# A change to a kernel

A Trainium2 kernel in raw Bass. Each change is traced through the code before it is run; then its result is given, and at the end why.

## The inputs

From the reference program:

~~~python
kernel_name = 'mk_seq_postln_d1_jaxref_r4_01a5a1'
~~~

The reference program's inputs, by name, type and shape:

~~~text
L0_attn_x: float32 [8, 512, 256]
L0_attn_Wkqv: float32 [4, 256, 768]
L0_attn_Wm1: float32 [4, 256, 512]
L0_attn_bm1: float32 [4, 512]
L0_attn_Wm2: float32 [4, 256, 256]
L0_attn_bm2: float32 [4, 256]
L0_attn_gn_g: float32 [4, 256]
L0_attn_gn_b: float32 [4, 256]
L0_attn_Wf1: float32 [4, 256, 512]
L0_attn_bf1: float32 [4, 512]
L0_attn_Wf2: float32 [4, 512, 256]
L0_attn_bf2: float32 [4, 256]
L0_attn_ln_g: float32 [4, 256]
L0_attn_ln_b: float32 [4, 256]
L0_ffn_Wr: float32 [256, 8]
L0_ffn_br: float32 [8]
L0_ffn_W1: float32 [8, 256, 1024]
L0_ffn_b1: float32 [8, 1024]
L0_ffn_W2: float32 [8, 1024, 256]
L0_ffn_b2: float32 [8, 256]
~~~

## The kernel

This version passes the check below. Parts that the changes do not touch are left out, as marked.

~~~python
from contextlib import ExitStack
import concourse.bass as bass
from concourse import mybir
F32 = mybir.dt.float32
F32R = mybir.dt.float32r
ALU = mybir.AluOpType
ACT = mybir.ActivationFunctionType
AX = mybir.AxisListType
P = 128
EPS = 1e-5
NITER = 25
THRESH = 1e-9
DMA = 16
def f32(ap):
    return ap.bitcast(F32)
def hold(eng, held):
    eng.sem_inc(held, 1)
class Step:
    def __init__(self, it, base, layer):
        self.it, self.base, self.layer = it, base, layer
def retention_layers(nc, x, Wkqv, Wm1, bm1, Wm2, bm2, gn_g, gn_b, Wf1, bf1, Wf2, bf2,
                     ln_g, ln_b, score_floor, h_store, folded):
    B, S, D = x.shape
    L = Wkqv.shape[0]
    DC = D // P
    TB = S // P
    MC = Wm1.shape[2] // P
    FC = Wf1.shape[2] // P
    SLOTS = 2
    A_, B_ = 0, 1
    PAIRS = B // SLOTS
    STEPS = L * PAIRS
    U = 4
    LC = 2 * MC + 4 * DC
    assert (DC, TB, MC, FC, U) == (2, 4, 4, 4, 4)
# ... lines 36 to 44 left out
    with ExitStack() as ctx:
        def sb(name, shape, dt=F32):
            return ctx.enter_context(nc.sbuf_tensor(name, shape, dt))
        def sem(name):
            return ctx.enter_context(nc.semaphore(name))
        def sems(name):
            return [sem(f"{name}{s}") for s in range(SLOTS)]
        ident = sb("ident", [P, P])
        ones_r = sb("ones_r", [P, P], F32R)
        mean_w = sb("mean_w", [P, P])
        neg_half = sb("neg_half", [P, TB])
        floor = sb("floor", [P, S])
# ... lines 57 to 64 left out
        def split_tiles(name, shape):
            return [[sb(f"{name}_{n}{s}", shape, F32R) for n in ("hi", "lo")] for s in range(SLOTS)]
        lc = slot_tiles("lc", [P, LC])
        lnv = slot_tiles("lnv", [P, 2 * D])
        lc_bm1, lc_bm2, lc_gg = ([c[:, a:b] for c in lc] for a, b in ((0, 4), (4, 6), (6, 8)))
# ... lines 70 to 73 left out
        hT_sp = split_tiles("hT", [P, DC, S])
        tu_sp = split_tiles("tu", [P, DC, S])
        ry_sp = split_tiles("ry", [P, DC, S])
        pf_sp = split_tiles("pf", [P, FC, S])
# ... lines 78 to 83 stand in the diff
        gsm = slot_tiles("gsm", [P, 12])
        zstat = slot_tiles("zstat", [P, TB, 6])
# ... lines 86 to 88 left out
        raw_m1 = h_out[B_][:, :, :].rearrange("p k d -> p (k d)").rearrange("p (c n) -> p c n", c=DC)
        w_t = tmp[B_][:, 0:3, :]
# ... lines 91 to 97 stand in the diff
        ident_zero, ident_ready, pool_consts = sem("ident_zero"), sem("ident_ready"), sem("pool_consts")
        const_psum, const_ready = sem("const_psum"), sem("const_ready")
        qkv_loaded, raw_loaded = sem("qkv_loaded"), sem("raw_loaded")
        wt_psum, wt_ready = sem("wt_psum"), sem("wt_ready")
        fold_psum, fold_out, fold_stored = sem("fold_psum"), sem("fold_out"), sem("fold_stored")
        w_hi, w_lo = ({m: sem(f"{m}_{n}") for m in SPANS} for n in ("hi", "lo"))
        lc_ready, lnv_loaded = sems("lc_ready"), sems("lnv_loaded")
        h_loaded, h_stored = sems("h_loaded"), sems("h_stored")
        h_hi, h_lo = sems("h_hi"), sems("h_lo")
# ... lines 107 to 115 stand in the diff
        f1_psum, f_ready, f_hi, f_lo = sems("f1_psum"), sems("f_ready"), sems("f_hi"), sems("f_lo")
        f2_psum, z_ready = sems("f2_psum"), sems("z_ready")
        zT_psum, z_kept, h_new = sems("zT_psum"), sems("z_kept"), sems("h_new")
        g_var, g_rstd, z_var, z_rstd = sems("g_var"), sems("g_rstd"), sems("z_var"), sems("z_rstd")
# ... lines 120 to 125 stand in the diff
                if isinstance(it, int):
                    return Step(it, it * U, layer)
                return Step(it, eng.snap(it * U), layer)
            def within(l):
                with eng.Fori(1, PAIRS) as p:
                    it = eng.snap(l * PAIRS + p)
                    body(at(it, l), at(eng.snap(it - 1), l), False)
            first(at(0, 0))
            within(0)
            with eng.Fori(1, L) as l:
                it = eng.snap(l * PAIRS)
                body(at(it, l), at(eng.snap(it - 1), eng.snap(l - 1)), True)
# ... lines 138 to 140 left out
        def _(sp):
            def chunks(w):
                return w.rearrange("(c p) n -> p c n", p=P)
            def load_fold_operands(l):
                if l:
                    sp.wait_ge(fold_psum, 3 * l)
                for i, dst in enumerate(raw_kqv):
                    sp.dma_start(dst.rearrange("p (c n) -> p c n", c=DC),
                                 chunks(Wkqv[l][:, i * D:(i + 1) * D])).then_inc(qkv_loaded, DMA)
                sp.dma_start(raw_m1, chunks(Wm1[l])).then_inc(qkv_loaded, DMA)
            def store_fold(l):
                sp.wait_ge(fold_out, 3 * l + 3)
                sp.dma_start(folded[l], raw[:, 0:FOLD]).then_inc(fold_stored, DMA)
            def load_plain_weights(l):
                for name, w in (("m2", Wm2), ("f1", Wf1), ("f2", Wf2)):
                    c = w.shape[1] // P
                    sp.dma_start(raw[:, SPANS[name]].rearrange("p (c n) -> p c n", c=c), chunks(w[l])).then_inc(raw_loaded, DMA)
            def next_weights(l):
                for name in SPANS:
                    sp.wait_ge(w_lo[name], l)
                sp.dma_start(raw[:, 0:FOLD], folded[l]).then_inc(raw_loaded, DMA)
                load_plain_weights(l)
            def load_lnv(s, l):
                sp.dma_start(lnv[s][:, 0:D], ln_g[bass.ds(l, 1), :].to_broadcast([P, D])).then_inc(lnv_loaded[s], DMA)
                sp.dma_start(lnv[s][:, D:2 * D], ln_b[bass.ds(l, 1), :].to_broadcast([P, D])).then_inc(lnv_loaded[s], DMA)
            def load_x(s, it):
                if not (isinstance(it, int) and it == 0):
                    sp.wait_ge(hT_psum[s], it * U)
                    sp.wait_ge(h_lo[s], it * U)
                sp.dma_start(h_in[s][:, :, :], x_v[it, s]).then_inc(h_loaded[s], DMA)
            def load_h(s, it):
                sp.wait_ge(hT_psum[s], it * U)
                sp.wait_ge(h_lo[s], it * U)
                sp.wait_ge(h_stored[s], (it - PAIRS + 2) * DMA)
                sp.dma_start(h_in[s][:, :, :], h_v[it, s]).then_inc(h_loaded[s], DMA)
            def store_h(s, it):
                sp.wait_ge(h_new[s], it * U + 2 * U)
                sp.dma_start(h_v[it + PAIRS, s], h_out[s][:, :, :]).then_inc(h_stored[s], DMA)
# ... lines 179 to 190 left out
            sp.dma_start(floor[:, :], score_floor).then_inc(consts_loaded, DMA)
# ... lines 192 to 199 left out
            sp.wait_ge(fold_stored, (L - 1) * DMA)
# ... lines 201 to 219 left out
        def _(pool):
# ... lines 221 to 224 left out
            nc.gpsimd.memset(f32(ones_r[:, :]), 1.0).then_inc(pool_consts, 1)
            nc.gpsimd.memset(neg_half[:, :], -0.5).then_inc(pool_consts, 1)
            nc.gpsimd.memset(mean_w[:, :], 1.0 / (P * DC)).then_inc(pool_consts, 1)
            pool.wait_ge(pool_consts, 3)
            def low_half(lo, full, hi, done, n):
                nc.gpsimd.tensor_tensor(out=lo, in0=full, in1=f32(hi), op=ALU.subtract).then_inc(done, n)
# ... lines 231 to 236 left out
            def mask_scores(s, at, blocks):
                for b in blocks:
                    pool.wait_ge(p_lo[s], at.base + b + 1)
                    hold(pool, pool_held)
# ... lines 241 to 246 left out
            def rstd_group(s, at):
                pool.wait_ge(g_var[s], at.base + U)
                nc.gpsimd.tensor_tensor(out=gsm[s][:, 5:6], in0=gsm[s][:, 5:6], in1=neg_half[:, 0:1], op=ALU.pow).then_inc(g_rstd[s], U)
# ... lines 250 to 257 stand in the diff
                if seam:
                    split_weight("qk", now.layer)
                split_h(A_, now)
                if seam:
                    split_weight("vm", now.layer)
                mask_scores(A_, now, (0,))
# ... lines 264 to 275 stand in the diff
                if seam:
# ... lines 277 to 293 stand in the diff
        def _(act):
            for s in range(SLOTS):
                act.sem_inc(z_kept[s], U)
            row = 0
            for l in range(L):
                for c in (bm1, bm2, gn_g, gn_b, bf1, bf2):
# ... lines 300 to 305 stand in the diff
                for i in range(3):
                    act.wait_ge(wt_psum, 3 * l + i + 1)
                    nc.scalar.activation(w_t[:, i, :], bank(B_, i), ACT.Copy).then_inc(wt_ready, 1)
# ... lines 309 to 313 left out
                for i, r in enumerate((3, 0, 1)):
                    act.wait_ge(fold_psum, 3 * l + i + 1)
                    nc.scalar.activation(raw[:, i * S:(i + 1) * S], bank(B_, r), ACT.Copy).then_inc(fold_out, 1)
            def high_weight(name, l):
                nc.scalar.activation(w_full[0][:, SPANS[name]], raw[:, SPANS[name]], ACT.Copy).then_inc(w_hi[name], 1)
            def next_high_weight(name, l, used, at):
# ... lines 320 to 325 stand in the diff
                    nc.scalar.activation(hT_sp[s][0][:, c, :], bank(s, 2 + c), ACT.Copy).then_inc(hT_hi[s], 2)
            def high_h(s, at):
                act.wait_ge(h_loaded[s], at.it * DMA + DMA)
                nc.scalar.activation(h_sp[s][0][:, :, :], h_in[s][:, :, :], ACT.Copy).then_inc(h_hi[s], U)
            def high_t(s, at):
                for c in range(DC):
                    act.wait_ge(t_psum[s], at.base + 2 * c + 2)
                    nc.scalar.activation(tu_sp[s][0][:, c, :], bank(s, 2 + c), ACT.Copy).then_inc(t_hi[s], 2)
            def high_p(s, at, blocks):
                for b in blocks:
                    act.wait_ge(s_psum[s], at.base + b + 1)
# ... lines 337 to 348 stand in the diff
                nc.scalar.activation(tu_sp[s][0][:, c, :], tmp[s][:, c, :], ACT.Copy).then_inc(u_hi[s], 2)
            def high_y(s, at):
                for c in range(DC):
                    act.wait_ge(y_ready[s], at.base + 2 * c + 2)
                    nc.scalar.activation(ry_sp[s][0][:, c, :], y[s][:, c, :], ACT.Copy).then_inc(y_hi[s], 2)
            def gelu(s, at, c):
                act.wait_ge(f1_psum[s], at.base + c + 1)
                nc.scalar.activation(tmp[s][:, c, :], bank(s, c), ACT.Gelu, bias=lc_bf1[s][:, c:c + 1]).then_inc(f_ready[s], 1)
            def high_f(s, at, c):
                act.wait_ge(f_ready[s], at.base + c + 1)
                nc.scalar.activation(pf_sp[s][0][:, c, :], tmp[s][:, c, :], ACT.Copy).then_inc(f_hi[s], 1)
# ... lines 360 to 364 left out
            def keep_z(s, at):
                act.wait_ge(h_new[s], at.base + U)
                for i in range(2):
                    act.wait_ge(zT_psum[s], at.base + 2 * i + 2)
                    nc.scalar.activation(z[s][:, 2 * i:2 * i + 2, :].rearrange("p k d -> p (k d)"), bank(s, i),
                                         ACT.Copy).then_inc(z_kept[s], 2)
            def body(now, before, seam):
# ... lines 372 to 374 left out
                if before:
                    gate(B_, before, 0)
                    high_h(A_, now)
# ... lines 378 to 383 stand in the diff
                high_t(A_, now)
                if seam:
                    next_high_weight("vm", now.layer, m_psum[B_], before)
# ... lines 387 to 390 left out
                high_p(A_, now, range(TB))
                if seam:
# ... lines 393 to 407 stand in the diff
                high_h(B_, now)
                if seam:
# ... lines 410 to 413 left out
                high_p(B_, now, range(TB - 1))
                high_y(A_, now)
# ... lines 416 to 421 stand in the diff
                act.wait_ge(fold_out, 3)
                for name in SPANS:
# ... lines 424 to 426 left out
                body(now, None, False)
            def tail(last):
# ... lines 429 to 434 stand in the diff
                high_f(B_, last, FC - 1)
# ... lines 436 to 442 stand in the diff
                dve.sem_inc(h_new[s], U)
            dve.wait_ge(const_ready, 1)
            def landed(ins, done, value):
                ins.then_inc(done, 1)
                dve.wait_ge(done, value)
            def sub_hi(lo, full, hi, done, n):
                nc.vector.tensor_tensor(out=lo, in0=full, in1=f32(hi), op=ALU.subtract).then_inc(done, n)
            def next_constants(s, l):
                nc.vector.tensor_copy(lc[s][:, :], const_cols[:, bass.ds(l * LC, LC)]).then_inc(lc_ready[s], 1)
            def low_hT(s, at):
# ... lines 453 to 462 stand in the diff
                    sub_hi(pf_sp[s][1][:, b, LO[b]:S], score_bank(s, b)[:, LO[b]:S], pf_sp[s][0][:, b, LO[b]:S], p_lo[s], 1)
# ... lines 464 to 470 stand in the diff
            def low_y(s, at):
# ... lines 472 to 494 stand in the diff
            def groupnorm_in(s, at):
                sq, mom, rstd, gain, off0, off = group_parts(s)
# ... lines 497 to 503 stand in the diff
                    ins = nc.vector.bn_aggr(gmv[s][:, c, :], gstat[s][:, c, :])
                landed(ins, gn_done[s], base + 2)
                landed(nc.vector.tensor_tensor(out=gin[s][:, 0:2], in0=gmv[s][:, :, 0], in1=lc_bm2[s], op=ALU.add), gn_done[s], base + 3)
                landed(nc.vector.tensor_tensor(out=sq, in0=gin[s][:, 0:2], in1=gin[s][:, 0:2], op=ALU.mult), gn_done[s], base + 4)
                nc.vector.scalar_tensor_tensor(out=gin[s][:, 2:4], in0=sq, scalar=EPS, in1=gmv[s][:, :, 1],
                                               op0=ALU.add, op1=ALU.add).then_inc(gn_in[s], U)
            def groupnorm_var(s, at):
# ... lines 511 to 517 stand in the diff
            def groupnorm_out(s, at):
                sq, mom, rstd, gain, off0, off = group_parts(s)
# ... lines 520 to 534 stand in the diff
            def residual(s, at, c):
                dve.wait_ge(f2_psum[s], at.base + 2 * c + 2)
                nc.vector.scalar_tensor_tensor(
                    out=y[s][:, c, :], in0=bank(s, c), scalar=lc_bf2[s][:, c:c + 1], in1=y[s][:, c, :],
                    op0=ALU.add, op1=ALU.add).then_inc(z_ready[s], 2)
            def layernorm_var(s, at):
                base = at.it * LN_CHAIN
                dve.wait_ge(z_kept[s], at.base + 2 * U)
                for k in range(TB):
                    ins = nc.vector.bn_stats(zstat[s][:, k, :], z[s][:, k, :])
                landed(ins, ln_done[s], base + 1)
                hold(dve, dve_held)
                for k in range(TB):
                    ins = nc.vector.bn_aggr(zmv[s][:, k, :], zstat[s][:, k, :])
                landed(ins, ln_done[s], base + 2)
                nc.vector.tensor_scalar(zr[s][:, :], zmv[s][:, :, 1], EPS, None, ALU.add).then_inc(z_var[s], U)
            def layernorm_out(s, at):
                dve.wait_ge(lnv_loaded[s], at.layer * (2 * DMA) + 2 * DMA)
                for k in range(TB):
                    ins = nc.vector.scalar_tensor_tensor(out=z[s][:, k, :], in0=z[s][:, k, :], scalar=zmv[s][:, k, 0:1],
                                                         in1=lnv[s][:, 0:D], op0=ALU.subtract, op1=ALU.mult)
                ins.then_inc(z_scaled[s], U)
                dve.wait_ge(z_scaled[s], at.base + U)
                dve.wait_ge(h_stored[s], at.it * DMA + DMA)
                dve.wait_ge(z_rstd[s], at.base + U)
                for k in range(TB):
                    ins = nc.vector.scalar_tensor_tensor(out=h_out[s][:, k, :], in0=z[s][:, k, :], scalar=zr[s][:, k:k + 1],
                                                         in1=lnv[s][:, D:2 * D], op0=ALU.mult, op1=ALU.add)
                ins.then_inc(h_new[s], U)
            def body(now, before, seam):
# ... lines 565 to 567 left out
                if seam:
                    dve.wait_ge(z_ready[A_], before.base + U)
                    hold(dve, dve_held)
# ... lines 571 to 582 stand in the diff
                    groupnorm_var(B_, before)
                low_p(A_, now, (1, 2, 3))
# ... lines 585 to 600 stand in the diff
                    residual(B_, before, 1)
                if seam:
                    dve.wait_ge(z_ready[B_], before.base + U)
# ... lines 604 to 620 stand in the diff
                    dve.wait_ge(lc_ready[s], 1)
                body(now, None, False)
# ... lines 623 to 637 stand in the diff
                layernorm_out(B_, last)
            run_steps(dve, first, body, tail)
        @block.tensor
        def _(pe):
            def mm3(out, w, x, first, last):
                nc.tensor.matmul(out, w[0], x[0], start=first, stop=False, skip_group_check=True)
                nc.tensor.matmul(out, w[0], x[1], start=False, stop=False, skip_group_check=True)
                return nc.tensor.matmul(out, w[1], x[0], start=False, stop=last, skip_group_check=True)
            def both(pair, *index):
                return [t[index] for t in pair]
            ALL = slice(None)
            def cols(n):
                return slice(n * P, (n + 1) * P)
            pe.wait_ge(ident_ready, 1)
            pe.wait_ge(pool_consts, 3)
            pe.wait_ge(consts_loaded, (6 * L + 1) * DMA)
            nc.tensor.transpose(bank(A_, 0)[:, 0:L * LC], const_rows[:, :], ident[0:L * LC, 0:L * LC]).then_inc(const_psum, 1)
            def fold(l):
                pe.wait_ge(qkv_loaded, 4 * DMA * (l + 1))
                if l:
                    pe.wait_ge(fold_out, 3 * l)
# ... lines 659 to 677 left out
            def transpose_h(s, at):
                pe.wait_ge(h_loaded[s], at.it * DMA + DMA)
# ... lines 680 to 691 left out
            def scores(s, at, blocks):
                for b in blocks:
# ... lines 694 to 696 left out
                    for k in range(DC):
                        pe.wait_ge(t_lo[s], at.base + 2 * k + 2)
# ... lines 699 to 701 left out
            def retain(s, at):
                def weighted_h(b):
                    q = slice(LO[b], S)
                    for c in range(DC):
# ... lines 706 to 708 left out
                        if b == TB - 1:
                            ins.then_inc(r_psum[s], 2)
# ... lines 711 to 713 left out
                for b in range(TB):
                    q = slice(LO[b], S)
                    pe.wait_ge(p_masked[s], at.base + max(b, 2) + 1)
                    for half in range(2):
                        ins = nc.tensor.matmul(bank(s, 0)[:, q], ones_r[:, :], pf_sp[s][half][:, b, q],
                                               start=b == 0 and half == 0, stop=b == TB - 1 and half == 1,
                                               skip_group_check=True)
                ins.then_inc(rowsum_psum[s], U)
                weighted_h(2)
                weighted_h(3)
            def gated_projection(s, at):
# ... lines 725 to 730 stand in the diff
                    ins.then_inc(m_psum[s], 1)
            def out_projection(s, at):
                w = weight("m2", DC)
                pe.wait_ge(w_lo["m2"], at.layer + 1)
# ... lines 735 to 745 stand in the diff
                pe.wait_ge(w_lo["f1"], at.layer + 1)
                for n in range(FC):
                    for k in range(DC):
                        pe.wait_ge(y_lo[s], at.base + 2 * k + 2)
                        ins = mm3(bank(s, n), both(w, ALL, k, cols(n)), both(ry_sp[s], ALL, k), k == 0, k == DC - 1)
                    ins.then_inc(f1_psum[s], 1)
            def down_projection(s, at, c):
                w = weight("f2", FC)
                pe.wait_ge(w_lo["f2"], at.layer + 1)
                for k in range(FC):
                    pe.wait_ge(f_lo[s], at.base + k + 1)
                    ins = mm3(bank(s, c), both(w, ALL, k, cols(c)), both(pf_sp[s], ALL, k), k == 0, k == FC - 1)
# ... lines 758 to 766 left out
            def body(now, before, seam):
# ... lines 768 to 779 left out
                if before:
                    group_moments(B_, before)
# ... lines 782 to 786 left out
                    fold(3)
                gated_projection(A_, now)
                if before:
                    down_projection(B_, before, 0)
                transpose_h(B_, now)
                if before:
# ... lines 793 to 801 stand in the diff
                for c in range(DC):
# ... lines 803 to 806 left out
            def tail(last):
# ... lines 808 to 810 left out
                group_moments(B_, last)
                up_projection(B_, last)
                for c in range(DC):
                    down_projection(B_, last, c)
                transpose_z(B_, last)
            run_steps(pe, first, body, tail)
def expert_mixture(nc, x, h_last, Wr, br, W1, b1, W2, b2, out):
    E, D, F = W1.shape
    B, S, _ = x.shape
    DC, FC, TB = D // P, F // P, S // P
    NB = B * TB
# ... lines 822 to 827 left out
    h_v = h_last.rearrange("i s (k p) d -> (i s) p k d", p=P)
    out_v = out.rearrange("t (k p) d -> t p k d", p=P)
    w1_v = W1.rearrange("e (c p) f -> e p c f", p=P)
    w2_v = W2.rearrange("e (c p) d -> e p c d", p=P)
    with ExitStack() as ctx:
        def sb(name, shape, dt=F32):
            return ctx.enter_context(nc.sbuf_tensor(name, shape, dt))
        def sem(name):
            return ctx.enter_context(nc.semaphore(name))
# ... lines 837 to 863 left out
        neg_half = sb("m_neg_half", [P, TB])
# ... lines 865 to 867 left out
        ps = ctx.enter_context(nc.psum_tensor("m_ps", [P, 8, 512], F32))
# ... lines 869 to 877 left out
        consts_loaded, ident_zero, ident_ready = sem("m_consts"), sem("m_ident_zero"), sem("m_ident_ready")
        b1_psum, b1_ready = sem("b1_psum"), sem("b1_ready")
        xh_loaded = [sem("xh_loaded_even"), sem("xh_loaded_odd")]
        x1_ready, x1_kept = sem("x1_ready"), sem("x1_kept")
        xT_psum, xT_full, xT_split, logits = sem("xT_psum"), sem("xT_full"), sem("xT_split"), sem("logits")
        raw_loaded, b2_loaded = sem("m_raw_loaded"), [sem("b2_loaded_even"), sem("b2_loaded_odd")]
        w_high, w1_split, w2_split = sem("w_high"), sem("w1_split"), sem("w2_split")
        hid_psum, hid_relu, hid_split, hid_used = sem("hid_psum"), sem("hid_relu"), sem("hid_split"), sem("hid_used")
        b2_added, out_added = sem("b2_added"), sem("out_added")
        y_ready, y_stored = sem("out_ready"), sem("out_stored")
        m_var, m_rstd = sem("m_var"), sem("m_rstd")
        dve_done, dve_held = sem("m_dve_done"), sem("m_dve_held")
        act_held, pool_held = sem("m_act_held"), sem("m_pool_held")
        block = ctx.enter_context(nc.Block())
        @block.sync
        def _(sp):
            def load_tile(t, parity):
                sp.dma_start(acc[:, bass.ds(t * TB, TB), :], x_v[t]).then_inc(xh_loaded[parity], DMA)
                sp.dma_start(xh[:, bass.ds(t * TB, TB), :], h_v[t]).then_inc(xh_loaded[parity], DMA)
            def load_weights(e):
                sp.dma_start(raw1[:, :].rearrange("p (c f) -> p c f", c=DC), w1_v[e]).then_inc(raw_loaded, DMA)
                sp.dma_start(raw2[:, :].rearrange("p (c d) -> p c d", c=FC), w2_v[e]).then_inc(raw_loaded, DMA)
            def load_bias(e, parity):
                sp.dma_start(b2_bc[:, parity, :], b2[bass.ds(e, 1), :].to_broadcast([P, D])).then_inc(b2_loaded[parity], DMA)
# ... lines 902 to 931 left out
        def _(pool):
# ... lines 933 to 938 left out
            nc.gpsimd.memset(neg_half[:, :], -0.5).then_inc(ident_zero, 1)
            pool.wait_ge(ident_zero, 2)
            def rstd_tokens(n, parity):
                pool.wait_ge(m_var, n + 1)
                nc.gpsimd.tensor_tensor(out=rstd[parity][:, :], in0=rstd[parity][:, :], in1=neg_half[:, :],
                                        op=ALU.pow).then_inc(m_rstd, 1)
            def split_x1(t, parity):
# ... lines 946 to 948 left out
                nc.gpsimd.tensor_tensor(out=lo, in0=x1Tf[parity][:, :, :], in1=f32(hi), op=ALU.subtract).then_inc(xT_split, 1)
# ... lines 950 to 958 left out
            def split_chunk(chunk, j):
                pool.wait_ge(hid_relu, chunk + j + 1 + RING)
                nc.gpsimd.tensor_tensor(out=hid[1][:, j % RING, :], in0=act32[:, j % FULL, :], in1=f32(hid[0][:, j % RING, :]),
                                        op=ALU.subtract).then_inc(hid_split, 1)
# ... lines 963 to 978 left out
        def _(act):
# ... lines 980 to 983 left out
            nc.scalar.activation(b1_cols[:, :], b1_bank[:, 0:E * FC], ACT.Copy).then_inc(b1_ready, 1)
# ... lines 985 to 1019 left out
        def _(dve):
# ... lines 1021 to 1023 left out
            def landed(ins, base=0):
                count[0] += 1
                ins.then_inc(dve_done, 1)
                dve.wait_ge(dve_done, base + count[0])
# ... lines 1028 to 1138 left out
            done = fixed + count[0]
# ... lines 1140 to 1145 left out
        def _(pe):
            def mm3(out, w, x, first, last):
                nc.tensor.matmul(out, w[0], x[0], start=first, stop=False, skip_group_check=True)
                nc.tensor.matmul(out, w[0], x[1], start=False, stop=False, skip_group_check=True)
                return nc.tensor.matmul(out, w[1], x[0], start=False, stop=last, skip_group_check=True)
            def cols(n):
                return slice(n * P, (n + 1) * P)
# ... lines 1153 to 1157 left out
            nc.tensor.transpose(b1_bank[:, 0:E * FC], b1_rows[:, :], ident[0:E * FC, 0:E * FC]).then_inc(b1_psum, 1)
# ... lines 1159 to 1185 left out
            pe.wait_ge(dve_done, B * 3 + 1)
# ... lines 1187 to 1227 left out
def build(nc, x, Wkqv, Wm1, bm1, Wm2, bm2, gn_g, gn_b, Wf1, bf1, Wf2, bf2, ln_g, ln_b,
          Wr, br, W1, b1, W2, b2, score_floor, out):
    B, S, D = x.shape
    L = Wkqv.shape[0]
    pairs = B // 2
    h_store = nc.dram_tensor("h_store", ((L + 1) * pairs, 2, S, D), F32, kind="Internal").ap()
    folded = nc.dram_tensor("folded", (L, P, 6 * D), F32, kind="Internal").ap()
    retention_layers(nc, x, Wkqv, Wm1, bm1, Wm2, bm2, gn_g, gn_b, Wf1, bf1, Wf2, bf2, ln_g, ln_b,
                     score_floor, h_store, folded)
    expert_mixture(nc, x, h_store[L * pairs:, :, :, :], Wr, br, W1, b1, W2, b2, out)
_INS = ["L0_attn_x", "L0_attn_Wkqv", "L0_attn_Wm1", "L0_attn_bm1", "L0_attn_Wm2", "L0_attn_bm2",
        "L0_attn_gn_g", "L0_attn_gn_b", "L0_attn_Wf1", "L0_attn_bf1", "L0_attn_Wf2", "L0_attn_bf2",
        "L0_attn_ln_g", "L0_attn_ln_b", "L0_ffn_Wr", "L0_ffn_br", "L0_ffn_W1", "L0_ffn_b1", "L0_ffn_W2", "L0_ffn_b2"]
def kernel(**inputs):
    import numpy as np
# ... lines 1243 to 1245 left out
    B, S, D = arrays["in_L0_attn_x"].shape
# ... lines 1247 to 1254 left out
~~~

## The check

Each version is built for the chip and then run in the instruction-level simulator with its race detector on. The run must end, and the outputs must be finite and agree with the reference within bounds. A version can fail by a data race, a semaphore race, a deadlock, NaN or inf, wrong values, a read of memory that it has not written, or a refusal by the build. The simulator fills memory that was never written with NaN and refuses most reads of bytes that still belong to an earlier tile.

## Change 1, to the kernel above

~~~diff
--- before.py
+++ after.py
@@ -78,6 +78,8 @@
         tmp = slot_tiles("tmp", [P, 4, S])
         y = slot_tiles("y", [P, DC, S])
         z = slot_tiles("z", [P, TB, D])
+        inv = [t[:, 0, :] for t in y]
+        warm = sb("warm", [P, 1])
         gstat = slot_tiles("gstat", [P, DC, 6])
         gmv = slot_tiles("gmv", [P, DC, 2])
         gin = slot_tiles("gin", [P, 2 * DC])
@@ -91,7 +93,7 @@
         ps = ctx.enter_context(nc.psum_tensor("ps", [P, 8, 512], F32))
         def bank(s, r):
             return ps[:, 4 * s + r, :]
-        GATE, VALUE = (1, 2), (0, 3)
+        GATE, VALUE, OUT, MOMENTS = (1, 3), (2, 0), (1, 2), 3
         def score_bank(s, b):
             return bank(s, (2 + b) % 4)
         consts_loaded = sem("consts_loaded")
@@ -107,9 +109,10 @@
         hT_psum, hT_hi, hT_lo = sems("hT_psum"), sems("hT_hi"), sems("hT_lo")
         t_psum, t_hi, t_lo = sems("t_psum"), sems("t_hi"), sems("t_lo")
         s_psum, p_hi, p_lo, p_masked = sems("s_psum"), sems("p_hi"), sems("p_lo"), sems("p_masked")
-        rowsum_psum, r_psum, r_scaled = sems("rowsum_psum"), sems("r_psum"), sems("r_scaled")
+        rowsum_psum, r_psum = sems("rowsum_psum"), sems("r_psum")
         r_hi, r_lo = sems("r_hi"), sems("r_lo")
-        m_psum, gate_ready, u_ready = sems("m_psum"), sems("gate_ready"), sems("u_ready")
+        m_psum, gate_scaled, value_scaled = sems("m_psum"), sems("gate_scaled"), sems("value_scaled")
+        gate_ready, u_ready = sems("gate_ready"), sems("u_ready")
         u_hi, u_lo = sems("u_hi"), sems("u_lo")
         m2_psum, gn_in, gn_psum = sems("m2_psum"), sems("gn_in"), sems("gn_psum")
         y_ready, y_hi, y_lo = sems("y_ready"), sems("y_hi"), sems("y_lo")
@@ -120,6 +123,7 @@
         z_scaled = sems("z_scaled")
         scale_done, gn_done, ln_done = sems("scale_done"), sems("gn_done"), sems("ln_done")
         dve_held, pool_held = sem("dve_held"), sem("pool_held")
+        table_warm = sem("table_warm")
         block = ctx.enter_context(nc.Block())
         def run_steps(eng, first, body, tail):
             def at(it, layer):
@@ -250,8 +254,8 @@
             def rstd_tokens(s, at):
                 pool.wait_ge(z_var[s], at.base + U)
                 nc.gpsimd.tensor_tensor(out=zr[s][:, :], in0=zr[s][:, :], in1=neg_half[:, :], op=ALU.pow).then_inc(z_rstd[s], U)
-            def split_f(s, at):
-                for c in range(FC):
+            def split_f(s, at, chunks):
+                for c in chunks:
                     pool.wait_ge(f_hi[s], at.base + c + 1)
                     low_half(pf_sp[s][1][:, c, :], tmp[s][:, c, :], pf_sp[s][0][:, c, :], f_lo[s], 1)
             def body(now, before, seam):
@@ -264,12 +268,11 @@
                 if before:
                     rstd_group(B_, before)
                 mask_scores(A_, now, (1, 2, 3))
-                if before:
-                    rstd_tokens(A_, before)
                 if seam:
                     split_weight("m2", now.layer)
                 if before:
-                    split_f(B_, before)
+                    split_f(B_, before, range(FC))
+                    rstd_tokens(A_, before)
                 if seam:
                     split_weight("f1", now.layer)
                 split_h(B_, now)
@@ -277,17 +280,18 @@
                     split_weight("f2", now.layer)
                 rstd_group(A_, now)
                 mask_scores(B_, now, range(TB))
-                split_f(A_, now)
+                split_f(A_, now, (0,))
                 if before:
                     rstd_tokens(B_, before)
+                split_f(A_, now, (1, 2, 3))
             def first(now):
                 for name in SPANS:
                     split_weight(name, 0)
                 body(now, None, False)
             def tail(last):
+                rstd_group(B_, last)
                 rstd_tokens(A_, last)
-                rstd_group(B_, last)
-                split_f(B_, last)
+                split_f(B_, last, range(FC))
                 rstd_tokens(B_, last)
             run_steps(pool, first, body, tail)
         @block.scalar
@@ -300,6 +304,7 @@
                     n = c.shape[1] // P
                     act.dma_start(const_rows[row:row + n, :], c[l].rearrange("(n p) -> n p", p=P)).then_inc(consts_loaded, DMA)
                     row += n
+            act.wait_ge(pool_consts, 3)
             act.wait_ge(const_psum, 1)
             nc.scalar.activation(const_cols[:, :], bank(A_, 0)[:, 0:L * LC], ACT.Copy).then_inc(const_ready, 1)
             def empty_fold(l):
@@ -320,6 +325,8 @@
                 act.wait_ge(used, at.base + U)
                 act.wait_ge(raw_loaded, l * (4 * DMA) + 3 * DMA)
                 high_weight(name, l)
+            def load_table(func):
+                nc.scalar.activation(warm[:, :], neg_half[:, 0:1], func)
             def high_hT(s, at):
                 for c in range(DC):
                     act.wait_ge(hT_psum[s], at.base + 2 * c + 2)
@@ -337,12 +344,12 @@
                     nc.scalar.activation(pf_sp[s][0][:, b, LO[b]:S], score_bank(s, b)[:, LO[b]:S], ACT.Copy).then_inc(p_hi[s], 1)
             def high_r(s, at):
                 for c in range(DC):
-                    act.wait_ge(r_scaled[s], at.base + 2 * c + 2)
-                    nc.scalar.activation(ry_sp[s][0][:, c, :], tmp[s][:, c, :], ACT.Copy).then_inc(r_hi[s], 2)
+                    act.wait_ge(r_psum[s], at.base + 2 * c + 2)
+                    nc.scalar.activation(ry_sp[s][0][:, c, :], bank(s, 2 + c), ACT.Copy).then_inc(r_hi[s], 2)
             def gate(s, at, c):
                 act.wait_ge(lc_ready[s], at.layer + 1)
-                act.wait_ge(m_psum[s], at.base + 2 * c + 1)
-                nc.scalar.activation(tmp[s][:, 2 + c, :], bank(s, GATE[c]), ACT.Silu,
+                act.wait_ge(gate_scaled[s], at.base + 2 * c + 2)
+                nc.scalar.activation(tmp[s][:, 2 + c, :], tmp[s][:, 2 + c, :], ACT.Silu,
                                      bias=lc_bm1[s][:, DC + c:DC + c + 1]).then_inc(gate_ready[s], 2)
             def high_u(s, at, c):
                 act.wait_ge(u_ready[s], at.base + 2 * c + 2)
@@ -378,6 +385,7 @@
                     high_u(B_, before, 0)
                     gate(B_, before, 1)
                     high_u(B_, before, 1)
+                    load_table(ACT.Gelu)
                 else:
                     high_h(A_, now)
                     empty_fold(1)
@@ -393,15 +401,17 @@
                     next_high_weight("m2", now.layer, m2_psum[B_], before)
                 if before:
                     high_y(B_, before)
+                    high_r(A_, now)
                     hidden(B_, before)
+                    high_f(B_, before, FC - 1)
                 else:
+                    high_r(A_, now)
                     empty_fold(3)
-                high_r(A_, now)
-                if before:
-                    high_f(B_, before, FC - 1)
+                load_table(ACT.Silu)
                 for c in range(DC):
                     gate(A_, now, c)
                     high_u(A_, now, c)
+                load_table(ACT.Gelu)
                 if seam:
                     next_high_weight("f1", now.layer, f1_psum[B_], before)
                 high_hT(B_, now)
@@ -416,6 +426,7 @@
                 high_p(B_, now, (TB - 1,))
                 hidden(A_, now)
                 high_f(A_, now, FC - 1)
+                load_table(ACT.Silu)
                 high_r(B_, now)
             def first(now):
                 empty_fold(0)
@@ -429,6 +440,7 @@
                 for c in range(DC):
                     gate(B_, last, c)
                     high_u(B_, last, c)
+                load_table(ACT.Gelu)
                 keep_z(A_, last)
                 high_y(B_, last)
                 hidden(B_, last)
@@ -436,7 +448,7 @@
                 keep_z(B_, last)
             assert L == 4
             run_steps(act, first, body, tail)
-        SCALE_CHAIN, GN_CHAIN, LN_CHAIN = 3, 9, 2
+        SCALE_CHAIN, GN_CHAIN, LN_CHAIN = 3, 10, 2
         @block.vector
         def _(dve):
             for s in range(SLOTS):
@@ -453,10 +465,9 @@
                 for c in range(DC):
                     dve.wait_ge(hT_hi[s], at.base + 2 * c + 2)
                     sub_hi(hT_sp[s][1][:, c, :], bank(s, 2 + c), hT_sp[s][0][:, c, :], hT_lo[s], 2)
-            def low_t(s, at):
-                for c in range(DC):
-                    dve.wait_ge(t_hi[s], at.base + 2 * c + 2)
-                    sub_hi(tu_sp[s][1][:, c, :], bank(s, 2 + c), tu_sp[s][0][:, c, :], t_lo[s], 2)
+            def low_t(s, at, c):
+                dve.wait_ge(t_hi[s], at.base + 2 * c + 2)
+                sub_hi(tu_sp[s][1][:, c, :], bank(s, 2 + c), tu_sp[s][0][:, c, :], t_lo[s], 2)
             def low_p(s, at, blocks):
                 for b in blocks:
                     dve.wait_ge(p_hi[s], at.base + b + 1)
@@ -464,7 +475,7 @@
             def low_r(s, at):
                 for c in range(DC):
                     dve.wait_ge(r_hi[s], at.base + 2 * c + 2)
-                    sub_hi(ry_sp[s][1][:, c, :], tmp[s][:, c, :], ry_sp[s][0][:, c, :], r_lo[s], 2)
+                    sub_hi(ry_sp[s][1][:, c, :], bank(s, 2 + c), ry_sp[s][0][:, c, :], r_lo[s], 2)
             def low_u(s, at, c):
                 dve.wait_ge(u_hi[s], at.base + 2 * c + 2)
                 sub_hi(tu_sp[s][1][:, c, :], tmp[s][:, c, :], tu_sp[s][0][:, c, :], u_lo[s], 2)
@@ -472,23 +483,35 @@
                 for c in range(DC):
                     dve.wait_ge(y_hi[s], at.base + 2 * c + 2)
                     sub_hi(ry_sp[s][1][:, c, :], y[s][:, c, :], ry_sp[s][0][:, c, :], y_lo[s], 2)
-            def scale_r(s, at):
+            def divisor(s, at):
                 base = at.it * SCALE_CHAIN
                 dve.wait_ge(rowsum_psum[s], at.base + U)
-                landed(nc.vector.tensor_tensor(out=tmp[s][:, 3, :], in0=bank(s, 0), in1=floor[:, :], op=ALU.max), scale_done[s], base + 1)
-                landed(nc.vector.scalar_tensor_tensor(out=tmp[s][:, 2, :], in0=bank(s, 0), scalar=-1.0, in1=tmp[s][:, 3, :],
-                                                      op0=ALU.mult, op1=ALU.max), scale_done[s], base + 2)
-                landed(nc.vector.reciprocal(tmp[s][:, 3, :], tmp[s][:, 2, :]), scale_done[s], base + 3)
-                for c in range(DC):
-                    dve.wait_ge(r_psum[s], at.base + 2 * c + 2)
-                    nc.vector.tensor_tensor(out=tmp[s][:, c, :], in0=bank(s, 2 + c), in1=tmp[s][:, 3, :],
-                                            op=ALU.mult).then_inc(r_scaled[s], 2)
+                landed(nc.vector.tensor_tensor(out=y[s][:, 1, :], in0=bank(s, 0), in1=floor[:, :], op=ALU.max), scale_done[s], base + 1)
+                nc.vector.scalar_tensor_tensor(out=y[s][:, 1, :], in0=bank(s, 0), scalar=-1.0, in1=y[s][:, 1, :],
+                                               op0=ALU.mult, op1=ALU.max).then_inc(scale_done[s], 1)
+            def invert(s, at):
+                base = at.it * SCALE_CHAIN
+                dve.wait_ge(scale_done[s], base + 2)
+                nc.vector.reciprocal(inv[s], y[s][:, 1, :]).then_inc(scale_done[s], 1)
+            def scaled(s, at, c, banks, out, which, done):
+                dve.wait_ge(m_psum[s], at.base + 2 * c + which)
+                dve.wait_ge(scale_done[s], at.it * SCALE_CHAIN + SCALE_CHAIN)
+                nc.vector.tensor_tensor(out=tmp[s][:, out + c, :], in0=bank(s, banks[c]), in1=inv[s], op=ALU.mult).then_inc(done[s], 2)
             def gated(s, at, c):
-                dve.wait_ge(m_psum[s], at.base + 2 * c + 2)
+                dve.wait_ge(value_scaled[s], at.base + 2 * c + 2)
                 dve.wait_ge(gate_ready[s], at.base + 2 * c + 2)
                 nc.vector.scalar_tensor_tensor(
-                    out=tmp[s][:, c, :], in0=bank(s, VALUE[c]), scalar=lc_bm1[s][:, c:c + 1],
+                    out=tmp[s][:, c, :], in0=tmp[s][:, c, :], scalar=lc_bm1[s][:, c:c + 1],
                     in1=tmp[s][:, 2 + c, :], op0=ALU.add, op1=ALU.mult).then_inc(u_ready[s], 2)
+            def gated_products(s, at):
+                scaled(s, at, 0, GATE, 2, 1, gate_scaled)
+                scaled(s, at, 0, VALUE, 0, 2, value_scaled)
+                gated(s, at, 0)
+                scaled(s, at, 1, GATE, 2, 1, gate_scaled)
+                low_u(s, at, 0)
+                scaled(s, at, 1, VALUE, 0, 2, value_scaled)
+                gated(s, at, 1)
+                low_u(s, at, 1)
             def group_parts(s):
                 sq, mom, rstd = gsm[s][:, 0:2], gsm[s][:, 2:4], gsm[s][:, 5:6]
                 return sq, mom, rstd, gsm[s][:, 6:8], gsm[s][:, 8:10], gsm[s][:, 10:12]
@@ -497,7 +520,7 @@
                 base = at.it * GN_CHAIN
                 for c in range(DC):
                     dve.wait_ge(m2_psum[s], at.base + 2 * c + 2)
-                    ins = nc.vector.bn_stats(gstat[s][:, c, :], bank(s, c))
+                    ins = nc.vector.bn_stats(gstat[s][:, c, :], bank(s, OUT[c]))
                 landed(ins, gn_done[s], base + 1)
                 hold(dve, dve_held)
                 for c in range(DC):
@@ -511,7 +534,7 @@
                 sq, mom, rstd, gain, off0, off = group_parts(s)
                 base = at.it * GN_CHAIN
                 dve.wait_ge(gn_psum[s], at.base + U)
-                landed(nc.vector.tensor_reduce(out=mom, in_=bank(s, 2)[:, 0:4].rearrange("p (q c) -> p q c", c=DC),
+                landed(nc.vector.tensor_reduce(out=mom, in_=bank(s, MOMENTS)[:, 0:4].rearrange("p (q c) -> p q c", c=DC),
                                                op=ALU.add, axis=AX.X), gn_done[s], base + 5)
                 nc.vector.scalar_tensor_tensor(out=rstd, in0=mom[:, 0:1], scalar=mom[:, 0:1], in1=mom[:, 1:2],
                                                op0=ALU.mult, op1=ALU.subtract, reverse1=True).then_inc(g_var[s], U)
@@ -520,15 +543,18 @@
                 base = at.it * GN_CHAIN
                 dve.wait_ge(g_rstd[s], at.base + U)
                 landed(nc.vector.tensor_scalar(gain, lc_gg[s], rstd, None, ALU.mult), gn_done[s], base + 6)
-                landed(nc.vector.scalar_tensor_tensor(out=off0, in0=lc_bm2[s], scalar=mom[:, 0:1], in1=gain,
-                                                      op0=ALU.subtract, op1=ALU.mult), gn_done[s], base + 7)
+                def gained(c):
+                    nc.vector.scalar_tensor_tensor(
+                        out=tmp[s][:, c, :], in0=bank(s, OUT[c]), scalar=gain[:, c:c + 1], in1=f32(hT_sp[s][0][:, c, :]),
+                        op0=ALU.mult, op1=ALU.add).then_inc(gn_done[s], 1)
+                nc.vector.scalar_tensor_tensor(out=off0, in0=lc_bm2[s], scalar=mom[:, 0:1], in1=gain,
+                                               op0=ALU.subtract, op1=ALU.mult).then_inc(gn_done[s], 1)
+                gained(0)
+                dve.wait_ge(gn_done[s], base + 7)
                 nc.vector.tensor_tensor(out=off, in0=off0, in1=lc_gb[s], op=ALU.add).then_inc(gn_done[s], 1)
-                for c in range(DC):
-                    ins = nc.vector.scalar_tensor_tensor(
-                        out=tmp[s][:, c, :], in0=bank(s, c), scalar=gain[:, c:c + 1], in1=f32(hT_sp[s][0][:, c, :]),
-                        op0=ALU.mult, op1=ALU.add)
-                landed(ins, gn_done[s], base + 9)
-                for c in range(DC):
+                gained(1)
+                for c in range(DC):
+                    dve.wait_ge(gn_done[s], base + 9 + c)
                     nc.vector.scalar_tensor_tensor(
                         out=y[s][:, c, :], in0=tmp[s][:, c, :], scalar=off[:, c:c + 1], in1=f32(hT_sp[s][1][:, c, :]),
                         op0=ALU.add, op1=ALU.add).then_inc(y_ready[s], 2)
@@ -571,12 +597,10 @@
                     next_constants(A_, now.layer)
                 low_hT(A_, now)
                 if before:
-                    for c in range(DC):
-                        gated(B_, before, c)
-                        low_u(B_, before, c)
-                low_t(A_, now)
-                if before:
-                    layernorm_var(A_, before)
+                    gated_products(B_, before)
+                low_t(A_, now, 0)
+                low_t(A_, now, 1)
+                if before:
                     groupnorm_in(B_, before)
                 low_p(A_, now, (0,))
                 if before:
@@ -585,16 +609,16 @@
                 if before:
                     groupnorm_out(B_, before)
                     low_y(B_, before)
-                scale_r(A_, now)
+                divisor(A_, now)
                 low_r(A_, now)
-                if before:
-                    layernorm_out(A_, before)
+                invert(A_, now)
+                if before:
+                    layernorm_var(A_, before)
                 if seam:
                     dve.wait_ge(lc_ready[A_], now.layer + 1)
-                for c in range(DC):
-                    gated(A_, now, c)
-                    low_u(A_, now, c)
-                if before:
+                gated_products(A_, now)
+                if before:
+                    layernorm_out(A_, before)
                     residual(B_, before, 0)
                 low_hT(B_, now)
                 if before:
@@ -604,17 +628,18 @@
                     hold(dve, dve_held)
                     next_constants(B_, now.layer)
                 groupnorm_in(A_, now)
-                low_t(B_, now)
+                low_t(B_, now, 0)
                 groupnorm_var(A_, now)
+                low_t(B_, now, 1)
                 groupnorm_out(A_, now)
                 low_y(A_, now)
                 low_p(B_, now, range(TB))
                 if before:
                     layernorm_var(B_, before)
-                scale_r(B_, now)
+                    layernorm_out(B_, before)
+                divisor(B_, now)
                 low_r(B_, now)
-                if before:
-                    layernorm_out(B_, before)
+                invert(B_, now)
             def first(now):
                 for s in range(SLOTS):
                     next_constants(s, 0)
@@ -623,15 +648,13 @@
             def tail(last):
                 for c in range(DC):
                     residual(A_, last, c)
-                for c in range(DC):
-                    gated(B_, last, c)
-                    low_u(B_, last, c)
-                layernorm_var(A_, last)
+                gated_products(B_, last)
                 groupnorm_in(B_, last)
-                layernorm_out(A_, last)
                 groupnorm_var(B_, last)
                 groupnorm_out(B_, last)
                 low_y(B_, last)
+                layernorm_var(A_, last)
+                layernorm_out(A_, last)
                 for c in range(DC):
                     residual(B_, last, c)
                 layernorm_var(B_, last)
@@ -725,6 +748,8 @@
                 w = weight("vm", DC)
                 pe.wait_ge(w_lo["vm"], at.layer + 1)
                 for r, n in ((GATE[0], DC), (VALUE[0], 0), (GATE[1], DC + 1), (VALUE[1], 1)):
+                    if r == 0:
+                        pe.wait_ge(scale_done[s], at.it * SCALE_CHAIN + 2)
                     for k in range(DC):
                         pe.wait_ge(r_lo[s], at.base + 2 * k + 2)
                         ins = mm3(bank(s, r), both(w, ALL, k, cols(n)), both(ry_sp[s], ALL, k), k == 0, k == DC - 1)
@@ -735,11 +760,11 @@
                 for c in range(DC):
                     for k in range(DC):
                         pe.wait_ge(u_lo[s], at.base + 2 * k + 2)
-                        ins = mm3(bank(s, c), both(w, ALL, k, cols(c)), both(tu_sp[s], ALL, k), k == 0, k == DC - 1)
+                        ins = mm3(bank(s, OUT[c]), both(w, ALL, k, cols(c)), both(tu_sp[s], ALL, k), k == 0, k == DC - 1)
                     ins.then_inc(m2_psum[s], 2)
             def group_moments(s, at):
                 pe.wait_ge(gn_in[s], at.base + U)
-                nc.tensor.matmul(bank(s, 2)[:, 0:2 * DC], mean_w[:, :], gin[s][:, :], start=True,
+                nc.tensor.matmul(bank(s, MOMENTS)[:, 0:2 * DC], mean_w[:, :], gin[s][:, :], start=True,
                                  stop=True).then_inc(gn_psum[s], U)
             def up_projection(s, at):
                 w = weight("f1", DC)
@@ -793,9 +818,9 @@
                     down_projection(B_, before, 1)
                 out_projection(A_, now)
                 project_t(B_, now)
+                group_moments(A_, now)
                 if before:
                     transpose_z(B_, before)
-                group_moments(A_, now)
                 scores(B_, now, range(TB))
                 up_projection(A_, now)
                 retain(B_, now)
~~~

### Trace

1. The hunks in order:
- `inv` aliases `y[s][:, 0, :]`; `warm` [P, 1] is new.
- Banks become `GATE=(1,3)`, `VALUE=(2,0)`, `OUT=(1,2)`, `MOMENTS=3`.
- `r_scaled` goes; `gate_scaled`, `value_scaled` and `table_warm` arrive.
- Pool: `split_f` takes chunks, and `rstd_tokens` and `rstd_group` move.
- ACT: a wait on `pool_consts`, `load_table`, `high_r` straight from banks 2 and 3, `gate` in place on `tmp`, and `high_r(A_)` moved.
- DVE: `low_t` per chunk, `divisor`/`invert`/`scaled`/`gated_products`, a groupnorm chain of 10, and layernorm calls moved.
- PE: a `scale_done` wait when `r == 0`, new banks, and `group_moments(A_)` before `transpose_z(B_)`.

2. Does `divisor` overwrite live `y`? It writes `y[s][:,1,:]` after `rowsum_psum >= base+U`. The old readers include residual (DVE), high_y (drained through `y_hi`) and PE's `transpose_z`. For B, `transpose_z(B_, before)` precedes `retain(B_, now)` on PE. For A the PE line is left out, but the passing DVE order ran `layernorm_var(A_, before)` before `low_p(A_, now, (0,))`. So z of A had to be transposed before the masked scores that retain needs. The Trainium skill's TensorE page states that matmuls complete in program order, so the rowsum increment covers it.

3. Scale chain counts. At it=0: max 1, abs-max 2, reciprocal 3. At it=1: 4, 5, 6. `invert` waits base+2, `scaled` waits it*3+3, PE waits it*3+2. All increments come from DVE, a strict FIFO, so each value names one instruction. The in-place second operation follows `landed`.

4. Bank 0 holds the row sum; VALUE[1] overwrites it. `if r == 0: pe.wait_ge(scale_done[s], ...+2)` follows both reads. Banks 2 and 3 hold r; the projection starts in bank 1, and within that first product waits `r_lo` for k=0 and k=1, so bank 2 is written only after `low_r` read both banks. Bank 1 last held score block 3, (2+3)%4=1, whose reader `low_p` precedes the mask that retain waits on. This closes.

5. `m_psum` waits: gate 0 → 1, value 0 → 2, gate 1 → 3, value 1 → 4, matching the loop order 1, 2, 3, 0. `gate_scaled` and `value_scaled` add 2 twice, making U=4 per step, and `gate` waits base+2 and base+4. The PSUM operands number at most one per Vector instruction.

6. Could ACT and DVE lock in `gated_products`? DVE issues scaled gate 0, value 0, gated 0, gate 1, then `low_u(0)`. ACT does gate 0, high_u 0, gate 1, high_u 1. `low_u(0)` needs high_u 0, which needs gated 0. `gate(1)` needs scaled gate 1, issued before `low_u(0)`. In the body, ACT's `gate(B_, before, 0)` now waits on DVE after `low_hT(A_)`. No `high_hT(A_)` is printed between lines 375 and `high_t(A_)`, so it stands in 372 to 374, ahead of the gate. No cycle.

7. Output banks. `out_projection` writes bank 1 after `u_lo` base+2 (gate 0 was read earlier), and bank 2 after base+4. Moments use bank 3, whose gate 1 value was read before `u_lo` reached base+4. `up_projection` writes bank 0 first, whose VALUE[1] was read; banks 1 to 3 come after both `y_lo`, which follow `gained(1)`. No bank is shared at one time.

8. Groupnorm chain: in 1 to 4, moments 5, gain 6, off0 7, gained(0) 8, off 9, gained(1) 10. The wait at 7 precedes `off`; waits at 9 and 10 precede the y writes. GN_CHAIN=10 matches. `inv` is overwritten here only after `low_u(1)`, whose wait chain passes through `gated(1)` and `value_scaled`.

9. Pool/DVE order. `layernorm_out(A_)` waits on `rstd_tokens(A_)`, behind `split_f(B_, before)`, fed by `hidden(B_)` before ACT's gates of A. `layernorm_out(B_)` now precedes `divisor(B_)`; its pow stands behind `mask_scores(B_)` and `split_f(A_, (0,))`. Those need `low_p(B_)` and `up_projection(A_)`, issued before `retain(B_)`; gelu of A follows `high_p(B_)`. No operand depends on `divisor(B_)`. Remaining chunks follow on Pool. In the tail, group B precedes tokens A on Pool, as on DVE.

10. Does the moved `high_r(A_, now)` block the first trip? It now precedes `empty_fold(3)`. PE's `fold(3)` needs ACT's copies, so `retain(A_)` must come before `fold(3)`; lines 782 to 786 are left out and decide this. The printed lines give no contrary order: `fold(3)` is the last call before `gated_projection(A_)`. In later trips `high_r(A_)` after `high_y(B_)` leaves `low_y(B_)` free, so either order of `up_projection(B_)` and `retain(A_)` advances.

11. `group_moments(A_)` moved before `transpose_z(B_)`: `gn_in` of A needs no z of B. `low_t(B_, 1)` after `groupnorm_var(A_)` needs only that moments product, which stands before `scores(B_)`. It closes.

12. `ry_sp` reuse: `high_r` waits `r_psum`, issued on PE after the previous `up_projection` of the same slot. ACT reads bank 2 or 3 before DVE does, through `r_hi`.

13. `load_table` reads `neg_half` after `pool_consts >= 3`; `warm` is written only by ACT, with waits through other engines between the calls, and never read. The immediate zero bias is ordinary. `warm` takes 4 bytes per partition and three more semaphores are net added, with `table_warm` unused.

14. Mathematics: inv varies along tokens and is equal on all partitions (ones matmul), so scaling W·r by inv before the bias equals the former W·(r·inv). Values agree up to rounding.

15. No fault is found. The riskiest new access is VALUE[1] into bank 0 over the row sum, closed by the `scale_done` wait; the remaining doubt is the unseen place of `fold(3)` relative to `retain(A_)`. The forecast is a pass.

Verdict before the run: it passes the check (chance of passing: 83 in 100).

### Result

The version failed with a data race.

~~~text
PsumBankConflict: PSUM bank conflict (core 0): PE WRITE(ps) and the earlier Activation READ(ps) both use PSUM bank 7, partitions 0-31, and nothing orders them: the earlier instruction is Activation instruction #63 and engine PE is only synchronized with Activation instructions through #62.
Prior Instruction I-841 : ACT Activation wait:S[fold_psum]>=10 out=[dt.float32@raw_set:[[4096, 128], [1, 512]]] in=[dt.float32@ps_set+3584:[[4096, 128], [1, 512]], 0, 1, 0] func=ActivationFunctionType.Copy  update:S[fold_out]++1
Current Instruction I-2869 :  PE Matmult out=[dt.float32@ps_set+3584:[[4096, 128], [1, 128]]] in=[dt.float32@ident_set:[[128, 128], [1, 128]], dt.float32@h_in1_set+128:[[1024, 128], [1, 128]]] start_tensor_calc=True stop_tensor_calc=True is_transpose=True tile_size=(128, 128) tile_position=(0, 0) 
~~~

## Trying a fix

PE transposes `h_in1` into bank 7, `bank(B_, 3)`, while Activation #63 may still read it; PE is synchronized only through #62. The wait `fold_psum>=10` is `3 * l + i + 1` at l=3, i=0, so #63 is the first output copy of `empty_fold(3)`. Before the change, that call preceded `high_r(A_, now)`, hence `r_hi`, `low_r` and the `r_lo` wait in `gated_projection(A_, now)` covered its copies before `transpose_h(B_, now)`. Change 1 placed `high_r(A_, now)` first in the `else` branch, so `r_lo` covers no copy. PE likely knows #62 through `wt_ready`. A repair must put the copies back ahead of `r_hi`. Swapping these two lines restores that for all three copies; the `if before` branch runs no `empty_fold` and keeps its move.

~~~diff
--- before.py
+++ after.py
@@ -406,6 +406,6 @@
                     high_f(B_, before, FC - 1)
                 else:
+                    empty_fold(3)
                     high_r(A_, now)
-                    empty_fold(3)
                 load_table(ACT.Silu)
                 for c in range(DC):
~~~

The wait for `r_lo` again covers the copies of `empty_fold(3)` before PE touches slot B's banks. The first trip regains its earlier ACT order, with `fold(3)` still ahead of `gated_projection(A_, now)`, so a new deadlock is unlikely. No count or space changes. The remaining risk is a fault in later trips that this early stop hid: the earlier use of `y`, the moved layernorm calls, or an alias in left-out lines. The traced chains make a pass the likelier outcome. Chance of passing: 83 in 100.

The patched version stopped with an error in the simulator.

~~~text
RuntimeError: Attempt to update semaphore #224 m_act_held but uncleared and last updated by pool_held
~~~

### A second try, on top of the first

The first fault is gone; another that it hid now shows: the expert mixture updates `m_act_held`, semaphore #224, which still holds the count that `pool_held` left. Change 1 frees `r_scaled` (two) and adds `gate_scaled`, `value_scaled` (two each) and `table_warm`: three more. `m_act_held` is the mixture's 32nd of 33 semaphores, and `pool_held` the last but one of the retention part. If freed numbers are reused last, in the reverse order in which the stack closes, 30 unused ones remain, then `table_warm`, `pool_held`, `dve_held`: likely 33 were unused before, exactly enough. A repair must save all three. Deleting unused `table_warm` saves one. Vector scales gate 0, value 0, gate 1, value 1 in order, so one counter per slot, waited at `2 * c + 1` and `2 * c + 2` as `m_psum` is, saves two.

~~~diff
--- before.py
+++ after.py
@@ -112,5 +112,5 @@
         rowsum_psum, r_psum = sems("rowsum_psum"), sems("r_psum")
         r_hi, r_lo = sems("r_hi"), sems("r_lo")
-        m_psum, gate_scaled, value_scaled = sems("m_psum"), sems("gate_scaled"), sems("value_scaled")
+        m_psum, scaled_ready = sems("m_psum"), sems("scaled_ready")
         gate_ready, u_ready = sems("gate_ready"), sems("u_ready")
         u_hi, u_lo = sems("u_hi"), sems("u_lo")
@@ -124,5 +124,4 @@
         scale_done, gn_done, ln_done = sems("scale_done"), sems("gn_done"), sems("ln_done")
         dve_held, pool_held = sem("dve_held"), sem("pool_held")
-        table_warm = sem("table_warm")
         block = ctx.enter_context(nc.Block())
         def run_steps(eng, first, body, tail):
@@ -349,5 +348,5 @@
             def gate(s, at, c):
                 act.wait_ge(lc_ready[s], at.layer + 1)
-                act.wait_ge(gate_scaled[s], at.base + 2 * c + 2)
+                act.wait_ge(scaled_ready[s], at.base + 2 * c + 1)
                 nc.scalar.activation(tmp[s][:, 2 + c, :], tmp[s][:, 2 + c, :], ACT.Silu,
                                      bias=lc_bm1[s][:, DC + c:DC + c + 1]).then_inc(gate_ready[s], 2)
@@ -494,10 +493,10 @@
                 dve.wait_ge(scale_done[s], base + 2)
                 nc.vector.reciprocal(inv[s], y[s][:, 1, :]).then_inc(scale_done[s], 1)
-            def scaled(s, at, c, banks, out, which, done):
+            def scaled(s, at, c, banks, out, which):
                 dve.wait_ge(m_psum[s], at.base + 2 * c + which)
                 dve.wait_ge(scale_done[s], at.it * SCALE_CHAIN + SCALE_CHAIN)
-                nc.vector.tensor_tensor(out=tmp[s][:, out + c, :], in0=bank(s, banks[c]), in1=inv[s], op=ALU.mult).then_inc(done[s], 2)
+                nc.vector.tensor_tensor(out=tmp[s][:, out + c, :], in0=bank(s, banks[c]), in1=inv[s], op=ALU.mult).then_inc(scaled_ready[s], 1)
             def gated(s, at, c):
-                dve.wait_ge(value_scaled[s], at.base + 2 * c + 2)
+                dve.wait_ge(scaled_ready[s], at.base + 2 * c + 2)
                 dve.wait_ge(gate_ready[s], at.base + 2 * c + 2)
                 nc.vector.scalar_tensor_tensor(
@@ -505,10 +504,10 @@
                     in1=tmp[s][:, 2 + c, :], op0=ALU.add, op1=ALU.mult).then_inc(u_ready[s], 2)
             def gated_products(s, at):
-                scaled(s, at, 0, GATE, 2, 1, gate_scaled)
-                scaled(s, at, 0, VALUE, 0, 2, value_scaled)
+                scaled(s, at, 0, GATE, 2, 1)
+                scaled(s, at, 0, VALUE, 0, 2)
                 gated(s, at, 0)
-                scaled(s, at, 1, GATE, 2, 1, gate_scaled)
+                scaled(s, at, 1, GATE, 2, 1)
                 low_u(s, at, 0)
-                scaled(s, at, 1, VALUE, 0, 2, value_scaled)
+                scaled(s, at, 1, VALUE, 0, 2)
                 gated(s, at, 1)
                 low_u(s, at, 1)
~~~

The retention part is back to its former number of semaphores, so the mixture should again find 33 unused ones. The shared counter rises by four a step, which matches `U`; the Vector engine makes every increment in program order, so a later one follows those that a wait counts. The risks are that the reuse order was inferred from one collision, and that a wrong value shows only at the end of the run. Chance of passing: 88 in 100.

The patched version passed the check.

The pass confirms both cures on the simulator; the patched version was not run on a chip. The swap returns one pair of ACT lines to their old first-trip order and gives up the early `high_r(A_, now)` there; later trips keep it. The shared counter adds no order. The first try ran the swap alone and no longer met the race; the shared counter never ran without the swap, nor apart from the deleted `table_warm`. The first try's "A repair must put the copies back ahead of `r_hi`" was too strict: a PE wait for all twelve `fold_out` increments before the first trip's `transpose_h(B_, now)` would order them too. So was the second try's "A repair must save all three": by its own guessed order, the shared counter with `table_warm` kept would also do, since nothing updates `table_warm`. The order in which freed semaphores are reused, like the `wt_ready` link to #62, stays a guess.

## Why change 1 failed

The deciding rule comes from the message and from the Trainium skill's PSUM page: a TensorE write and a ScalarE read in one bank and quadrant must be ordered. Before the change, the order came from ACT's FIFO: `r_hi` came after the fold copies, and `r_lo` carried that to PE.

On a chip an overlap raises `PSUM_COLLISION` and can spoil the folded weights. Whether the 24 matmuls in between always hide the copy is not run.

The second fault has its own rule, given by its message: a semaphore that still holds a count from one owner may not be updated by another. The overview page of the Trainium skill gives a NeuronCore 256 semaphores; some are reserved, and the two parts of this kernel draw on the others in turn. The change took three more in the first part, so the second part reached used ones. Giving the three back was enough in the run.

The trace in hindsight. Step 10 went wrong. It asked "Does the moved `high_r(A_, now)` block the first trip?" and tested only for deadlock. It never asked what `empty_fold(3)` before `high_r` had ordered. The `-`/`+` lines show the swap, the printed PE calls `gated_projection(A_, now)` and `transpose_h(B_, now)` show no `fold_out` wait between them (part of `transpose_h` is left out, and the message confirms that no order exists), and `high_hT` reads `bank(s, 2 + c)`, so the transposes fill banks 6 and 7.

Step 7's "No bank is shared at one time" covered only the new output banks and left out the fold results in B's banks. Step 15 put the doubt on `fold(3)` against `retain(A_)`, a different pair, and called the bank 0 access the riskiest.

Step 13 counted "three more semaphores" and saw `table_warm` unused, but did not ask whether `expert_mixture` would still find clean ones. The counts in steps 3, 5 and 8 hold on recount: 3, 4 and 10 per step.

To carry over. When a copy out of PSUM moves behind another instruction on its engine, list every later access by another engine to that bank and quadrant, and check that its waits still imply the copy. A semaphore of the instruction it used to precede may have been the only order. When a change adds semaphores, check also that the parts that run later still find cleared ones.
